# Two pre-layer-norm transformer layers with causal attention, circulant FFN and expert mixture

A Trainium2 kernel in raw Bass, and a series of changes to it. Each change is traced through the code, then its result is given.

`setup` loads the weights, builds the transposed and circulant matrices on Tensor, and fills the constant parts of the row buffers. For each layer, `prepare` normalises the tokens, projects Q, K and V, splits Q and K into three bf16 parts and stores them to DRAM. It also loads the first two groups as rows into `q_rows` and `k_rows`. `attention` loads the rest and runs scores and value products on one queue and exponentials and masks on two others, and `finish` adds the output projection and, in layer 0, the feed-forward step; `experts` closes layer 1. Inside a block the queues run in parallel and are ordered by semaphores, with the phase semaphores starting at 1, which `past` accounts for. The engines are joined where a block ends.

## The inputs

The reference program's inputs, by name, type and shape:

~~~text
L0_attn_x: float32 [4, 1024, 128]
L0_attn_W_qkv: float32 [384, 128]
L0_attn_W_out: float32 [128, 128]
L0_ffn_w_freq_real: float32 [128, 128]
L0_ffn_w_freq_imag: float32 [128, 128]
L0_ffn_bias: float32 [128]
L1_attn_Wq: float32 [8, 8]
L1_attn_Wk: float32 [8, 8]
L1_attn_Wv: float32 [8, 8]
L1_attn_Wu: float32 [128, 128]
L1_attn_bu: float32 [128]
L1_ffn_wg1: float32 [128, 32]
L1_ffn_bg1: float32 [32]
L1_ffn_wg2: float32 [32, 8]
L1_ffn_w_in: float32 [8, 128, 256]
L1_ffn_w_out: float32 [8, 256, 128]
~~~

## The kernel

This version passes the check below. Parts that the changes do not touch are left out, as marked.

~~~python
import numpy as np
import concourse.bass as bass
from concourse import mybir
from contextlib import ExitStack
FP32 = mybir.dt.float32
BF16 = mybir.dt.bfloat16
ALU = mybir.AluOpType
ACT = mybir.ActivationFunctionType
AX = mybir.AxisListType
B, T, D = 4, 1024, 128
HEADS = 16
DH = D // HEADS
P = 128
TT = T // P
NT = B * TT
E, HID, G = 8, 256, 32
HJ = HID // P
EPS = 1e-5
SCALE = (DH ** -0.5, D ** -0.5)
GH = 4
GROUPS = HEADS // GH
Q_PART = (0, 1, 2, 0, 1, 0)
K_PART = (0, 0, 0, 1, 1, 2)
PARTS = 3
SPLIT = DH * len(Q_PART)
SHIFT = 2
SHIFT_ROW = 96
TWO_ONES = 1.0 + 0x3F80 / 2 ** 23
LOW = -1.0e30
C_ID, C_COS, C_SIN, C_NSIN, C_TRI, C_HEAD, C_TIE, C_END = np.cumsum([0, P, P, P, P, 512, HEADS, 64])
BANK = 512
SCORE_BANKS = 4
OUT_BANK = 4
RING_BANK, RING_DEPTH = 5, 3
SCORE_BANKFULS = [[(4, 0, 0)], [(0, 0, 0), (2, 0, P)], [(5, 0, 0)], [(1, 0, 0), (5, 4, 2 * P)], [(6, 0, 0)],
                  [(3, 0, 0)], [(7, 0, 0)], [(4, 4, 0), (6, 4, P)], [(7, 4, 0)]]
SCORE_FILLS = [(hh, n) for hh in range(GH) for n in range(len(SCORE_BANKFULS))]
NF = len(SCORE_FILLS)
NEXT = 12
FIRST_SHIFT_AT = 2
SHIFT_AT = 5
def piece_is_full(i, k0):
    return i >= 4 and k0 == 0
def piece_width(i, k0):
    return BANK if piece_is_full(i, k0) else P * (i + 1 - k0)
STEP_UNITS = [
# ... lines 47 to 53 left out
STEPS = len(STEP_UNITS)
HALF_END = (1, 5)
UNITS = [len(x) for x in STEP_UNITS]
UNITS_PER_GROUP = sum(UNITS)
# ... lines 58 to 67 left out
def unit_number(g, s, u):
    return g * UNITS_PER_GROUP + sum(UNITS[:s]) + u
FIRST_SLOT = (0, 8, 4, 0, 4, 8)
SLOTS = 9
def prob_slot(s, u):
    return FIRST_SLOT[s] + u
# ... lines 74 to 77 left out
def value_pieces(s):
    return sorted({(kb, half) for unit in STEP_UNITS[s] for _, kb, half in unit})
def ring_of_group(g, last):
    def exists(group):
        return not last or group < GROUPS
# ... lines 83 to 145 left out
MASKED_STEPS = (0, 1, 4, 5)
def masked_number(g, s):
    return g * sum(UNITS[x] for x in MASKED_STEPS) + sum(UNITS[x] for x in MASKED_STEPS if x <= s)
LAG = 2
OUT_LAG = 2
COPY_BACK = 1
LAST_RING_SHARE = 0.85
VALUES_COST = 4
ORDER = {last: batch_order(last) for last in (False, True)}
RING = {last: [x for x in ORDER[last] if x[0] in ("score", "shift", "out")] for last in (False, True)}
FIRST = first_order()
FIRST_RING = [x for x in FIRST if x[0] in ("score", "shift")]
COPIES = {last: copies(ORDER[last]) for last in (False, True)}
RING_FIRST = len(FIRST_RING)
RING_BATCH = len(RING[False])
assert RING_BATCH % RING_DEPTH == 0
class Memory:
    def __init__(self, nc, ctx):
        def sb(name, shape, dt=FP32):
            return ctx.enter_context(nc.sbuf_tensor(name, shape, dt))
# ... lines 166 to 208 left out
        self.psum = ctx.enter_context(nc.psum_tensor("psum", [P, 8, BANK], FP32))
        self.q_dram = nc.dram_tensor("q_split", (HEADS, PARTS, DH, B * T), BF16, kind="Internal").ap()
        self.k_dram = nc.dram_tensor("k_split", (HEADS, PARTS, DH, B * T), BF16, kind="Internal").ap()
    def split(self, odd, n):
        att = self.att[:, :, :].rearrange("p (n t) d -> p n (t d)", t=TT)
        slot = 3 * odd + n // 2
        place = att[:, slot, :] if slot < B else self.probs[:, 6 + slot - B, :]
        return place.bitcast(BF16)[:, (n % 2) * T:(n % 2 + 1) * T]
Q0, K0, V0, O0, Q1, K1, V1, O1, CIRC = range(9)
def past(count):
    return count + 1
def stand(engine, semaphore, value, passed):
    engine.wait_ge(semaphore, past(value))
    engine.sem_inc(passed, 1)
PREPARE_SEMAPHORES = ("ln_step", "std_ready", "xn_ready", "turned", "xnt_ready", "q_made", "k_made", "v_made", "high_made",
                      "rest_made", "middle_made", "low_made", "v_copied", "stored")
ATTENTION_SEMAPHORES = ("ring_filled", "ring_read", "shift_ready", "shift_loaded", "rows_loaded0", "rows_loaded1",
                        "rows_loaded2", "rows_loaded3", "unit_filled", "exp_done", "masked", "values_done", "vg_ready",
                        "out_copied", "den_ready", "max_step")
FINISH_SEMAPHORES = ("att_moved", "att_turned", "att_t_ready", "att_made", "att_added", "ln_step", "std_ready", "xn_ready",
                     "xn_turned", "xnt_ready", "ffn_made", "bias_added", "ffn_added", "gate_hidden", "gate_gelu",
                     "logits_made")
EXPERT_SEMAPHORES = ("logits_moved", "gate_exp", "gate_step", "hidden_made", "gelu_done", "expert_made", "mixed", "stored")
def setup(nc, m, dram, sem, phase_semaphores):
    ident = m.const[:, C_ID:C_COS]
    cos, sin, nsin = (m.const[:, c:c + P] for c in (C_COS, C_SIN, C_NSIN))
    loaded, head_loaded, repeated, made, used, half, ready = (
        sem(n) for n in ("setup_loaded", "setup_w8_loaded", "setup_w8_repeated", "setup_psum", "setup_evacuated",
                         "setup_half", "setup_ready"))
    x_loaded, bias_loaded, own = sem("setup_x_loaded"), sem("setup_bias_loaded"), sem("setup_memset")
    with nc.Block() as block:
        @block.sync
        def _(sp):
            sp.dma_start(m.const[:, :], dram["consts"]).then_inc(loaded, 16)
            sp.dma_start(m.raw[:, 0:3, :], dram["L0_attn_W_qkv"].rearrange("(n o) c -> o n c", o=P)).then_inc(loaded, 16)
            sp.dma_start(m.raw[:, 3, :], dram["L0_attn_W_out"]).then_inc(loaded, 16)
            sp.dma_start(m.raw[:, 4, :], dram["L1_attn_Wu"]).then_inc(loaded, 16)
            sp.dma_start(m.raw[:, 5, :], dram["L0_ffn_w_freq_real"]).then_inc(loaded, 16)
            sp.dma_start(m.raw[:, 6, :], dram["L0_ffn_w_freq_imag"]).then_inc(loaded, 16)
            sp.dma_start(m.x[:, :, :], dram["L0_attn_x"].rearrange("b (t p) d -> p (b t) d", p=P)).then_inc(x_loaded, 16)
            sp.dma_start(m.w_in[:, :, :], dram["L1_ffn_w_in"].rearrange("e d h -> d e h")).then_inc(m.experts_loaded, 16)
            sp.dma_start(m.w_out[:, :, :, :], dram["L1_ffn_w_out"].rearrange("e (j h) d -> h e j d", h=P)).then_inc(m.experts_loaded, 16)
            for semaphore in phase_semaphores:
                sp.sem_inc(semaphore, 1)
            sp.wait_ge(x_loaded, 16)
        @block.scalar
        def _(act):
            for n, name in enumerate(("L1_attn_Wq", "L1_attn_Wk", "L1_attn_Wv")):
                act.dma_start(m.w8[:, n, :], dram[name]).then_inc(head_loaded, 16)
            act.dma_start(m.bias_ffn[:, :], dram["L0_ffn_bias"].rearrange("(a d) -> a d", a=1).broadcast_to([P, D])).then_inc(bias_loaded, 16)
            act.dma_start(m.bias_u[:, :], dram["L1_attn_bu"].rearrange("(a d) -> a d", a=1).broadcast_to([P, D])).then_inc(bias_loaded, 16)
            act.dma_start(m.wg1[:, :], dram["L1_ffn_wg1"]).then_inc(bias_loaded, 16)
            act.dma_start(m.bg1[:, :], dram["L1_ffn_bg1"].rearrange("(g a) -> g a", a=1)).then_inc(bias_loaded, 16)
            act.dma_start(m.wg2[:, :], dram["L1_ffn_wg2"]).then_inc(bias_loaded, 16)
            act.wait_ge(bias_loaded, 5 * 16)
        @block.gpsimd
        def _(pool):
            k_words = m.k_rows[:, :, :, :].rearrange("p g h t -> p (g h t)").bitcast(FP32)
            nc.gpsimd.memset(k_words[0:SHIFT_ROW, :], 0.0).then_inc(own, 1)
            nc.gpsimd.memset(k_words[SHIFT_ROW:P, :], TWO_ONES).then_inc(own, 1)
            pool.wait_ge(own, 2)
            nc.gpsimd.memset(m.vg[:, :, :, :, :], 0.0).then_inc(own, 1)
            nc.gpsimd.memset(m.eps[:, :], EPS).then_inc(own, 1)
            pool.wait_ge(own, 4)
            nc.gpsimd.memset(m.vg[:, :, :, :, DH:DH + 1], 1.0).then_inc(own, 1)
            pool.wait_ge(own, 5)
        @block.vector
        def _(dve):
            nc.vector.memset(m.q_rows[:, :, :, :].rearrange("p g h t -> p (g h t)").bitcast(FP32), 0.0).then_inc(ready, 1)
            dve.wait_ge(head_loaded, 3 * 16)
            for n in range(3):
                nc.vector.tensor_copy(m.w8r[:, n, :, :], m.w8[:, n, :].unsqueeze(1).broadcast_to([DH, HEADS, DH])).then_inc(repeated, 1)
            dve.wait_ge(loaded, 6 * 16)
            nc.vector.tensor_copy(m.ident_bf[:, :], ident).then_inc(ready, 1)
            dve.wait_ge(made, 1)
            nc.vector.tensor_copy(m.w[:, Q0:O0 + 1, :].rearrange("p a b -> p (a b)"), m.psum[:, 0, :]).then_inc(used, 1)
            dve.wait_ge(made, 2)
            for n in range(3):
                nc.vector.tensor_tensor(
                    m.w[:, Q1 + n, :].rearrange("p (h o) -> p h o", o=DH),
                    m.psum[:, 1, n * DH:(n + 1) * DH].unsqueeze(1).broadcast_to([P, HEADS, DH]),
                    m.const[:, C_HEAD:C_TIE].unsqueeze(2).broadcast_to([P, HEADS, DH]), ALU.mult).then_inc(used, 1)
            nc.vector.tensor_copy(m.w[:, O1, :], m.psum[:, 1, P:2 * P]).then_inc(used, 1)
            dve.wait_ge(made, 3)
            nc.vector.tensor_copy(m.dft[:, :, :].rearrange("p a b -> p (a b)"), m.psum[:, 2, 0:2 * P]).then_inc(half, 1)
            dve.wait_ge(made, 4)
            nc.vector.tensor_scalar(m.w[:, CIRC, :], m.psum[:, 3, 0:P], 1.0 / D, None, ALU.mult).then_inc(used, 1)
            dve.wait_ge(used, 6)
            dve.wait_ge(ready, 2)
        @block.tensor
        def _(pe):
            pe.wait_ge(loaded, 6 * 16)
            for n in range(4):
                last = nc.tensor.transpose(m.psum[:, 0, n * P:(n + 1) * P], m.raw[:, n, :], ident)
            last.then_inc(made, 1)
            pe.wait_ge(repeated, 3)
            for n in range(3):
                nc.tensor.matmul(m.psum[:, 1, n * DH:(n + 1) * DH], m.w8r[:, n, :, :].rearrange("o h c -> o (h c)"),
                                 ident[0:DH, 0:DH], start=True, stop=True)
            nc.tensor.transpose(m.psum[:, 1, P:2 * P], m.raw[:, 4, :], ident).then_inc(made, 1)
            real, imag = m.raw[:, 5, :], m.raw[:, 6, :]
            nc.tensor.matmul(m.psum[:, 2, 0:P], real, cos, start=True, stop=False)
            nc.tensor.matmul(m.psum[:, 2, 0:P], imag, sin, start=False, stop=True)
            nc.tensor.matmul(m.psum[:, 2, P:2 * P], imag, cos, start=True, stop=False)
            nc.tensor.matmul(m.psum[:, 2, P:2 * P], real, nsin, start=False, stop=True).then_inc(made, 1)
            pe.wait_ge(half, 1)
            nc.tensor.matmul(m.psum[:, 3, 0:P], m.dft[:, 0, :], cos, start=True, stop=False)
            nc.tensor.matmul(m.psum[:, 3, 0:P], m.dft[:, 1, :], nsin, start=False, stop=True).then_inc(made, 1)
def statistics(nc, m, t, step):
    nc.vector.bn_stats(m.stats[:, t, :], m.x[:, t, :]).then_inc(step, 1)
PAIR = 2 * TT
LN_STEPS = 2 * PAIR + 1
def deviations(nc, m, act, pair, step, std_ready):
    tiles = slice(pair * PAIR, (pair + 1) * PAIR)
    act.wait_ge(step, past(LN_STEPS * pair + 2 * PAIR))
    nc.scalar.activation(m.std[:, tiles], m.mv[:, tiles, 1], ACT.Sqrt, bias=m.eps[:, :]).then_inc(std_ready, 1)
def normalise(nc, m, dve, pair, step, std_ready, turned, xn_ready):
    tiles = slice(pair * PAIR, (pair + 1) * PAIR)
    stand(dve, step, LN_STEPS * pair + PAIR, m.passed)
    for t in range(pair * PAIR, (pair + 1) * PAIR):
        nc.vector.bn_aggr(m.mv[:, t, :], m.stats[:, t, :]).then_inc(step, 1)
    dve.wait_ge(std_ready, past(pair + 1))
    nc.vector.reciprocal(m.rstd[:, tiles], m.std[:, tiles]).then_inc(step, 1)
    dve.wait_ge(step, past(LN_STEPS * (pair + 1)))
    for b in (2 * pair, 2 * pair + 1):
        if pair > 0:
            dve.wait_ge(turned, past(2 * (b - 1)))
        for t in range(TT):
            n = b * TT + t
            last = nc.vector.tensor_scalar(m.xn2[:, b % 2, t, :], m.x[:, n, :], m.mv[:, n, 0:1], m.rstd[:, n:n + 1],
                                           ALU.subtract, ALU.mult)
        last.then_inc(xn_ready, 1)
def transposes(nc, m, pe, src, bank, turned):
    for half in (0, 1):
        for t in range(4):
            last = nc.tensor.transpose(m.psum[:, bank + half, t * P:(t + 1) * P], src(4 * half + t), m.const[:, C_ID:C_COS])
        last.then_inc(turned, 1)
def project_tokens(nc, m, src_t, weight, bank, made):
    for t in range(TT):
        last = nc.tensor.matmul(m.psum[:, bank + t // 4, (t % 4) * P:(t % 4 + 1) * P], src_t[:, t * P:(t + 1) * P],
                                weight, start=True, stop=True)
    last.then_inc(made, 1)
STORES = 2 * PARTS * 16
def prepare(nc, m, layer, sems, rows_loaded):
    wq, wk, wv = ((Q0, K0, V0), (Q1, K1, V1))[layer]
    (ln_step, std_ready, xn_ready, turned, xnt_ready, q_made, k_made, v_made, high_made, rest_made, middle_made, low_made,
     v_copied, stored) = sems
    scales = (SCALE[layer], 1.0)
    QB, KB, VB = 2, 4, 6
    made = (q_made, k_made)
    def bank_pair(bank):
        return m.psum[:, bank:bank + 2, :].rearrange("p a b -> p (a b)")
    with nc.Block() as block:
        @block.vector
        def _(dve):
            for pair in range(B // 2):
                for t in range(pair * PAIR, (pair + 1) * PAIR):
                    nc.vector.bn_stats(m.stats[:, t, :], m.x[:, t, :]).then_inc(ln_step, 1)
                normalise(nc, m, dve, pair, ln_step, std_ready, turned, xn_ready)
            with dve.Fori(0, B // 2) as i:
                for odd in (0, 1):
                    dve.wait_ge(low_made, past(4 * i + 2 * odd))
                    for n, bank in ((0, QB), (1, KB)):
                        dve.wait_ge(high_made, past(4 * i + 2 * odd + n + 1))
                        nc.vector.scalar_tensor_tensor(m.rest[:, n, :], bank_pair(bank), scales[n], m.split(odd, 3 * n),
                                                       ALU.mult, ALU.subtract).then_inc(rest_made, 1)
                    dve.wait_ge(stored, past(2 * STORES * i))
                    for n in (0, 1):
                        dve.wait_ge(middle_made, past(4 * i + 2 * odd + n + 1))
                        nc.vector.tensor_tensor(m.split(odd, 3 * n + 2), m.rest[:, n, :], m.split(odd, 3 * n + 1),
                                                ALU.subtract).then_inc(low_made, 1)
        @block.scalar
        def _(act):
            v = m.v[:, :, :].rearrange("p (i k t) d -> p i k (t d)", k=2, t=TT)
            def copy_transposes(i):
                act.wait_ge(v_made, past(2 * i))
                for odd in (0, 1):
                    for half in (0, 1):
                        act.wait_ge(turned, past(4 * i + 2 * odd + half + 1))
                        nc.scalar.activation(m.xn2_t[:, odd, half * BANK:(half + 1) * BANK], m.psum[:, half, :],
                                             ACT.Copy).then_inc(xnt_ready, 1)
            def parts(i):
                act.wait_ge(stored, past(2 * STORES * i))
                for odd in (0, 1):
                    for n, bank in ((0, QB), (1, KB)):
                        act.wait_ge(made[n], past(2 * i + odd + 1))
                        nc.scalar.activation(m.split(odd, 3 * n), bank_pair(bank), ACT.Copy, scale=scales[n]).then_inc(high_made, 1)
                    act.wait_ge(v_made, past(2 * i + odd + 1))
                    nc.scalar.activation(v[:, i, odd, :], bank_pair(VB), ACT.Copy).then_inc(v_copied, 1)
                    for n in (0, 1):
                        act.wait_ge(rest_made, past(4 * i + 2 * odd + n + 1))
                        nc.scalar.activation(m.split(odd, 3 * n + 1), m.rest[:, n, :], ACT.Copy).then_inc(middle_made, 1)
            deviations(nc, m, act, 0, ln_step, std_ready)
            copy_transposes(0)
            deviations(nc, m, act, 1, ln_step, std_ready)
            parts(0)
            copy_transposes(1)
            parts(1)
        @block.tensor
        def _(pe):
            with pe.Fori(0, B // 2) as i:
                for odd in (0, 1):
                    pe.wait_ge(xn_ready, past(2 * i + odd + 1))
                    pe.wait_ge(xnt_ready, past(4 * i + 2 * odd))
                    transposes(nc, m, pe, lambda t: m.xn2[:, odd, t, :], 0, turned)
                for odd in (0, 1):
                    pe.wait_ge(xnt_ready, past(4 * i + 2 * odd + 2))
                    for n, weight, bank in ((0, wq, QB), (1, wk, KB)):
                        pe.wait_ge(rest_made, past(4 * i + 2 * odd - 1 + n) if odd else past(4 * i))
                        for half in (0, 1):
                            last = nc.tensor.matmul(m.psum[:, bank + half, :], m.w[:, weight, :],
                                                    m.xn2_t[:, odd, half * BANK:(half + 1) * BANK], start=True, stop=True)
                        last.then_inc(made[n], 1)
                    pe.wait_ge(v_copied, past(2 * i + odd))
                    project_tokens(nc, m, m.xn2_t[:, odd, :], m.w[:, wv, :], VB, v_made)
        @block.sync
        def _(sp):
            dests = [d.rearrange("h r d (i k t) -> r i k h d t", k=2, t=T) for d in (m.q_dram, m.k_dram)]
            for i in range(B // 2):
                for odd in (0, 1):
                    for part, part_made in enumerate((high_made, middle_made, low_made)):
                        for n in (0, 1):
                            sp.wait_ge(part_made, past(4 * i + 2 * odd + n + 1))
                            sp.dma_start(dests[n][part, i, odd], m.split(odd, 3 * n + part)).then_inc(stored, 16)
                if i == 0:
                    sp.wait_ge(stored, past(2 * STORES))
                    for g in (0, 1):
                        load_rows(m, sp, g, 0, rows_loaded)
            if layer == 0:
                sp.wait_ge(m.experts_loaded, 2 * 16)
ROW_LOADS = (3 + len(K_PART)) * 16
def load_rows(m, engine, g, b, rows_loaded):
    src_q, src_k = (d.rearrange("(g h) r d (b t) -> g b r d h t", h=GH, b=B)[g % GROUPS, b] for d in (m.q_dram, m.k_dram))
    for first, count in ((0, 3), (3, 2), (5, 1)):
        engine.dma_start(m.q_rows[first * DH:(first + count) * DH, g % GROUPS, :, :],
                         src_q[0:count].rearrange("r d h t -> (r d) h t")).then_inc(rows_loaded[g % GROUPS], 16)
    for block, part in enumerate(K_PART):
        engine.dma_start(m.k_rows[block * DH:(block + 1) * DH, g % GROUPS, :, :],
                         src_k[part]).then_inc(rows_loaded[g % GROUPS], 16)
def attention(nc, m, layer, sems, stored):
    ring_filled, ring_read, shift_ready, shift_loaded = sems[0:4]
    rows_loaded = sems[4:4 + GROUPS]
    unit_filled, exp_done, masked, values_done, vg_ready, out_copied, den_ready, max_step = sems[4 + GROUPS:]
    UB = GROUPS * UNITS_PER_GROUP
    SB = GROUPS * STEPS
    MB = masked_number(GROUPS, -1)
# ... lines 455 to 466 left out
    with nc.Block() as block:
        @block.sync
        def _(sp):
            def store_shift(g, copied):
                sp.wait_ge(ring_read, past(copied))
                dst = m.q_rows[SHIFT_ROW:SHIFT_ROW + SHIFT, g % GROUPS, :, :].rearrange("s h (i t) -> s (h i) t", t=P)
                sp.dma_start(dst, m.shift_t[:, :]).then_inc(shift_loaded, 16)
            sp.wait_ge(stored, past(STORES * B))
            store_shift(0, FIRST_RING.index(("shift", 0)) + 1)
            def body(b, last):
                for g in range(GROUPS):
                    if not (last and g + 2 >= GROUPS):
                        sp.wait_ge(unit_filled, past(UB * b + UNITS_PER_GROUP * g))
                        load_rows(m, sp, g + 2, b + (g + 2) // GROUPS, rows_loaded)
                    if not (last and g + 1 >= GROUPS):
                        store_shift(g + 1, ring_count(b, RING[last].index(("shift", g + 1)) + 1))
            over_batches(sp, body)
            sp.wait_ge(shift_loaded, past(16 * B * GROUPS))
        @block.tensor
        def _(pe):
            def fill_ring(item, b, n):
# ... lines 488 to 491 left out
                if kind == "score":
                    hh, n_fill = item[2:]
                    buf = g % GROUPS
                    if (hh, n_fill) == (0, 0):
                        pe.wait_ge(rows_loaded[buf], past(ROW_LOADS * ((0 if b is None else b) + g // GROUPS + 1)))
                    for i, k0, col in SCORE_BANKFULS[n_fill]:
                        w = piece_width(i, k0)
# ... lines 499 to 571 left out
        def _(act):
            def exponential(unit, b):
                g, s, u = unit
                n = unit_number(g, s, u)
                act.wait_ge(unit_filled, past(UB * b + n + 1))
                if u == 0:
                    act.wait_ge(values_done, past(SB * b + steps_before_slot(g, s)))
                nc.scalar.activation(m.probs[:, prob_slot(s, u), :],
                                     m.psum[:, 2 * (n % 2):2 * (n % 2) + 2, :].rearrange("p a b -> p (a b)"),
                                     ACT.Exp).then_inc(exp_done, 1)
            for unit in units_of(FIRST):
                exponential(unit, 0)
            def body(b, last):
                def copy_out(g, half):
                    act.wait_ge(values_done, past(SB * b + STEPS * g + HALF_END[half] + 1))
                    if g > 0:
                        act.wait_ge(ring_filled, past(ring_count(b, RING[last].index(("out", g - 1, half)) + 1)))
                    nc.scalar.activation(m.out_t[:, half * BANK:(half + 1) * BANK], m.psum[:, OUT_BANK, :], ACT.Copy).then_inc(out_copied, 1)
                for unit in units_of(ORDER[last]):
                    exponential(unit, b)
                    for (g, half), after in COPIES[last].items():
                        if after == unit:
                            copy_out(g, half)
                for (g, half), after in COPIES[last].items():
                    if after is None:
                        copy_out(g, half)
            over_batches(act, body)
        @block.gpsimd
        def _(pool):
            v = m.v[:, :, :].rearrange("p (b t) (g h d) -> p b g t h d", b=B, g=GROUPS, h=GH)
            def lay_values(g, b):
                nc.gpsimd.tensor_copy(m.vg[:, g % 2, :, :, 0:DH], v[:, b + g // GROUPS, g % GROUPS]).then_inc(vg_ready, 1)
            lay_values(0, 0)
            if layer == 1:
                nc.gpsimd.tensor_tensor(m.x[:, :, :], m.x[:, :, :], m.bias_u[:, :].unsqueeze(1).broadcast_to([P, NT, D]), ALU.add)
            def mask(unit, b):
                g, s, u = unit
                tiles = [col for _, kb, half, col in columns(STEP_UNITS[s][u]) if kb // 4 == half]
                if not tiles:
                    return
                stand(pool, exp_done, UB * b + unit_number(g, s, u) + 1, m.passed)
                probs = m.probs[:, prob_slot(s, u), :]
                if len(tiles) == GH:
                    tiled = [probs.rearrange("p (n c) -> p n c", n=GH)[:, :, 0:P]]
                else:
                    tiled = [probs.rearrange("p (n c) -> p n c", n=2)[:, :, 0:P], probs[:, T - P:T].unsqueeze(1)]
                assert [n * T // GH for n in range(GH)] == tiles or tiles == [0, BANK, T - P]
                for tile in tiled:
                    done = nc.gpsimd.affine_select(out=tile, in_=tile, compare_op=ALU.is_ge, fill=0.0, base=0,
                                                   pattern=[[0, tile.shape[1]], [1, P]], channel_multiplier=-1)
                done.then_inc(masked, 1)
            for unit in units_of(FIRST):
                mask(unit, 0)
            def body(b, last):
                for unit in units_of(ORDER[last]):
                    mask(unit, b)
                    g = unit[0]
                    if unit[1:] == (3, 0) and not (last and g + 1 >= GROUPS):
                        pool.wait_ge(values_done, past(SB * b + STEPS * g))
                        lay_values(g + 1, b)
            over_batches(pool, body)
        @block.vector
        def _(dve):
            def take(item, b, n):
                kind, g = item[0], item[1]
                bank = ring_bank(b, n)
                if kind == "score":
# ... lines 639 to 654 left out
                    if (hh, n_fill) == SCORE_FILLS[-1]:
                        dve.wait_ge(ring_read, past(ring_count(b, n) + 1))
                        late = m.max_a[:, g % 2, :, 4:TT]
                        nc.vector.tensor_tensor(late, late, m.max_b[:, g % 2, :, 4:TT], ALU.max).then_inc(max_step, 1)
                        dve.wait_ge(max_step, past(2 * group_count(b, g) + 1))
                        flat = m.max_a[:, g % 2, :, :]
                        nc.vector.tensor_scalar(m.shift[:, 0, :, :], flat, -1.0, None, ALU.mult).then_inc(max_step, 1)
                        dve.wait_ge(max_step, past(2 * group_count(b, g) + 2))
                        nc.vector.scalar_tensor_tensor(m.shift[:, 1, :, :], flat, -1.0, m.shift[:, 0, :, :],
                                                       ALU.mult, ALU.subtract).then_inc(shift_ready, 1)
                elif kind == "shift":
                    dve.wait_ge(ring_filled, past(ring_count(b, n) + 1))
# ... lines 667 to 669 left out
                else:
# ... lines 671 to 677 left out
                    nc.vector.tensor_tensor(att, outs[:, :, :, 0:DH], rden.unsqueeze(3).broadcast_to([P, 4, GH, DH]),
                                            ALU.mult).then_inc(ring_read, 1)
            for n, item in enumerate(FIRST_RING):
                take(item, None, n)
# ... lines 682 to 685 left out
def finish(nc, m, layer, sems):
# ... lines 687 to 690 left out
    TURNED, MADE = (0, 2), (4, 6)
    HIDDEN = (6, TURNED[1])
    gate_g = m.xn2_t[0:G, :, :]
    x = m.x[:, :, :].rearrange("p (b f t) d -> p b f (t d)", b=B, f=2)
    with nc.Block() as block:
        @block.tensor
        def _(pe):
            with pe.Fori(0, B // 2) as i:
                for odd in (0, 1):
                    pe.wait_ge(att_moved, past(2 * i + odd + 1))
                    pe.wait_ge(att_t_ready, past(4 * i))
                    transposes(nc, m, pe, lambda t: m.att2[:, odd, t, :], TURNED[odd], att_turned)
                for odd in (0, 1):
                    pe.wait_ge(att_t_ready, past(4 * i + 2 * odd + 2))
                    pe.wait_ge(att_added, past(4 * i))
                    project_tokens(nc, m, m.att2_t[:, odd, :], m.w[:, wo, :], MADE[odd], att_made)
            logits = m.psum[:, LOGITS, 0:NT * E].rearrange("p (i k t e) -> p i k t e", k=2, t=TT, e=E)
            with pe.Fori(0, B // 2) as i:
                if moe:
                    pe.wait_ge(gate_gelu, past(2 * i))
                for odd in (0, 1):
                    pe.wait_ge(xn_ready, past(2 * i + odd + 1))
                    pe.wait_ge(xnt_ready, past(4 * i))
                    transposes(nc, m, pe, lambda t: m.xn2[:, odd, t, :], TURNED[odd], xn_turned)
                pe.wait_ge(att_added, past(2 * B))
                if not moe:
                    for odd in (0, 1):
                        pe.wait_ge(xnt_ready, past(4 * i + 2 * odd + 2))
                        pe.wait_ge(ffn_added, past(4 * i))
                        project_tokens(nc, m, m.xn2_t[:, odd, :], m.w[:, CIRC, :], MADE[odd], ffn_made)
                else:
                    xn_t = m.xn_t_all.rearrange("p (i k) c -> p i k c", k=2)
                    pe.wait_ge(xnt_ready, past(4 * i + 4))
                    for odd in (0, 1):
                        for half in (0, 1):
                            last = nc.tensor.matmul(m.psum[0:G, HIDDEN[odd] + half, :], m.wg1[:, :],
                                                    xn_t[:, i, odd, half * BANK:(half + 1) * BANK], start=True, stop=True)
                        last.then_inc(gate_hidden, 1)
                    for odd in (0, 1):
                        pe.wait_ge(gate_gelu, past(2 * i + odd + 1))
                        for t in range(TT):
                            last = nc.tensor.matmul(logits[:, i, odd, t, :], gate_g[:, odd, t * P:(t + 1) * P], m.wg2[:, :],
                                                    start=True, stop=True)
                        last.then_inc(logits_made, 1)
        @block.scalar
        def _(act):
            def copy_transposes(i, to, turned, ready):
                for odd in (0, 1):
                    for half in (0, 1):
                        act.wait_ge(turned, past(4 * i + 2 * odd + half + 1))
                        nc.scalar.activation(to(odd)[:, half * BANK:(half + 1) * BANK], m.psum[:, TURNED[odd] + half, :],
                                             ACT.Copy).then_inc(ready, 1)
            with act.Fori(0, B // 2) as i:
                act.wait_ge(att_made, past(2 * i))
                copy_transposes(i, lambda odd: m.att2_t[:, odd, :], att_turned, att_t_ready)
            deviations(nc, m, act, 0, ln_step, std_ready)
            for i in range(B // 2):
                if not moe:
                    act.wait_ge(ffn_made, past(2 * i))
                    copy_transposes(i, lambda odd: m.xn2_t[:, odd, :], xn_turned, xnt_ready)
                else:
                    copy_transposes(i, lambda odd: m.xn_t_all[:, 2 * i + odd, :], xn_turned, xnt_ready)
                if i == 0:
                    deviations(nc, m, act, 1, ln_step, std_ready)
                if moe:
                    for odd in (0, 1):
                        act.wait_ge(gate_hidden, past(2 * i + odd + 1))
                        act.wait_ge(logits_made, past(2 * i))
                        nc.scalar.activation(gate_g[:, odd, :], m.psum[0:G, HIDDEN[odd]:HIDDEN[odd] + 2, :].rearrange("p a b -> p (a b)"),
                                             ACT.Gelu, bias=m.bg1[:, :]).then_inc(gate_gelu, 1)
        @block.gpsimd
        def _(pool):
            att = m.att[:, :, :].rearrange("p (i k t) d -> p i k t d", k=2, t=TT)
            with pool.Fori(0, B // 2) as i:
                for odd in (0, 1):
                    stand(pool, att_turned, 4 * i, m.passed)
                    nc.gpsimd.tensor_copy(m.att2[:, odd, :, :], att[:, i, odd, :, :]).then_inc(att_moved, 1)
            if not moe:
                for b in range(B):
                    pool.wait_ge(xn_ready, past(b + 1))
                    tokens = m.x[:, b * TT:(b + 1) * TT, :]
                    nc.gpsimd.tensor_tensor(tokens, tokens, m.bias_ffn[:, :].unsqueeze(1).broadcast_to([P, TT, D]),
                                            ALU.add).then_inc(bias_added, 1)
        @block.vector
        def _(dve):
            for pair in range(B // 2):
                for b in (2 * pair, 2 * pair + 1):
                    dve.wait_ge(att_made, past(b + 1))
                    for half in (0, 1):
                        nc.vector.tensor_tensor(x[:, b, half, :], x[:, b, half, :], m.psum[:, MADE[b % 2] + half, :],
                                                ALU.add).then_inc(att_added, 1)
                    stand(dve, att_added, 2 * b + 2, m.passed)
                    for t in range(b * TT, (b + 1) * TT):
                        nc.vector.bn_stats(m.stats[:, t, :], m.x[:, t, :]).then_inc(ln_step, 1)
                normalise(nc, m, dve, pair, ln_step, std_ready, xn_turned, xn_ready)
            if not moe:
                for b in range(B):
                    dve.wait_ge(ffn_made, past(b + 1))
                    dve.wait_ge(bias_added, past(b + 1))
                    for half in (0, 1):
                        nc.vector.tensor_tensor(x[:, b, half, :], x[:, b, half, :], m.psum[:, MADE[b % 2] + half, :],
                                                ALU.add).then_inc(ffn_added, 1)
LOGITS = 4
def experts(nc, m, out, sems):
    logits_moved, gate_exp, gate_step, hidden_made, gelu_done, expert_made, mixed, stored = sems
    GELUS = E * HJ
    gate = m.gate
    def over_batches(engine, body):
        with engine.Fori(0, B - 1) as b:
            body(b, False)
        body(B - 1, True)
    with nc.Block() as block:
        @block.tensor
        def _(pe):
            def hidden(b, e):
                for j in range(HJ):
                    if e > 0:
                        pe.wait_ge(gelu_done, past(GELUS * b + HJ * (e - 1) + j + 1))
                    for half in (0, 1):
                        last = nc.tensor.matmul(m.psum[:, 2 * j + half, :], m.w_in[:, e % E, j * P:(j + 1) * P],
                                                m.xn_t_all[:, b + e // E, half * BANK:(half + 1) * BANK], start=True, stop=True)
                    last.then_inc(hidden_made, 1)
            def expert(b, e):
                bank = 4 + 2 * (e % 2)
                pe.wait_ge(gelu_done, past(GELUS * b + HJ * (e + 1)))
                pe.wait_ge(logits_moved, past(1))
                pe.wait_ge(mixed, past(E * b + e))
                for t in range(TT):
                    for j in range(HJ):
                        last = nc.tensor.matmul(m.psum[:, bank + t // 4, (t % 4) * P:(t % 4 + 1) * P],
                                                m.hidden[:, 2 * (e % 2) + j, t * P:(t + 1) * P], m.w_out[:, e, j, :],
                                                start=(j == 0), stop=(j == HJ - 1))
                last.then_inc(expert_made, 1)
            hidden(0, 0)
            def body(b, last):
                for e in range(E):
                    if not (last and e == E - 1):
                        hidden(b, e + 1)
                    expert(b, e)
            over_batches(pe, body)
        @block.scalar
        def _(act):
            def gelu(b, e):
                for j in range(HJ):
                    act.wait_ge(hidden_made, past(GELUS * b + HJ * e + j + 1))
                    if e > 0:
                        act.wait_ge(expert_made, past(E * b + e - 1))
                    nc.scalar.activation(m.hidden[:, 2 * (e % 2) + j, :], m.psum[:, 2 * j:2 * j + 2, :].rearrange("p a b -> p (a b)"),
                                         ACT.Gelu).then_inc(gelu_done, 1)
            act.wait_ge(logits_moved, past(1))
            nc.scalar.activation(gate[:, 1, :], gate[:, 0, :], ACT.Exp).then_inc(gate_exp, 1)
            gelu(0, 0)
            def body(b, last):
                for e in range(E):
                    if not (last and e == E - 1):
                        gelu(b, e + 1)
            over_batches(act, body)
        @block.vector
        def _(dve):
            xt = m.x[:, :, :].rearrange("p (b t) d -> p b t d", b=B)
            top = gate[:, 3, :].rearrange("p (b t e) -> p b t e", b=B, e=E)
            steps = [0]
            def step(instruction):
                steps[0] += 1
                instruction.then_inc(gate_step, 1)
# ... lines 856 to 861 left out
            step(nc.vector.tensor_reduce(m.gate_col[:, 0, :], logits, axis=AX.X, op=ALU.max))
            nc.vector.tensor_tensor(by_tile(gate[:, 0, :]), logits, over(m.gate_col[:, 0, :]), ALU.subtract).then_inc(logits_moved, 1)
            dve.wait_ge(gate_exp, past(1))
            step(nc.vector.tensor_reduce(m.gate_col[:, 1, :], by_tile(gate[:, 1, :]), axis=AX.X, op=ALU.add))
# ... lines 866 to 877 left out
            step(nc.vector.tensor_reduce(gate[:, 0, :], m.gate_pairs[:, 0, :, :], axis=AX.X, op=ALU.add))
            nc.vector.scalar_tensor_tensor(gate[:, 3, :], gate[:, 0, :], 2.0, gate[:, 2, :], ALU.is_lt, ALU.mult).then_inc(mixed, 1)
            with dve.Fori(0, B) as b:
                for e in range(E):
                    dve.wait_ge(expert_made, past(E * b + e + 1))
                    dve.wait_ge(mixed, past(E * b + e + 1))
                    bank = 4 + 2 * (e % 2)
                    for t in range(TT):
                        last = nc.vector.scalar_tensor_tensor(
                            xt[:, b, t, :], m.psum[:, bank + t // 4, (t % 4) * P:(t % 4 + 1) * P],
                            top[:, b, t, e:e + 1], xt[:, b, t, :], ALU.mult, ALU.add)
                    last.then_inc(mixed, 1)
        @block.sync
        def _(sp):
            with sp.Fori(0, B) as b:
                sp.wait_ge(mixed, past(E * b + E + 1))
                sp.dma_start(out.rearrange("b (t p) d -> b p t d", p=P)[b],
                             m.x[:, :, :].rearrange("p (b t) d -> p b t d", b=B)[:, b]).then_inc(stored, 16)
            sp.wait_ge(stored, past(16 * B))
def preln_two_layers(nc, dram, out):
    with ExitStack() as ctx:
        def sem(name):
            return ctx.enter_context(nc.semaphore(name))
        m = Memory(nc, ctx)
        m.passed = sem("passed")
        m.experts_loaded = sem("experts_loaded")
        prep, att, fin = ([[sem(f"{kind}{layer}_{name}") for name in names] for layer in (0, 1)] for kind, names in
                          (("prep", PREPARE_SEMAPHORES), ("att", ATTENTION_SEMAPHORES), ("fin", FINISH_SEMAPHORES)))
        moe = [sem(f"moe_{name}") for name in EXPERT_SEMAPHORES]
        rows_loaded = [att[layer][4:4 + GROUPS] for layer in (0, 1)]
        setup(nc, m, dram, sem, [semaphore for phase in prep + att + fin + [moe] for semaphore in phase])
        for layer in (0, 1):
            prepare(nc, m, layer, prep[layer], rows_loaded[layer])
            attention(nc, m, layer, att[layer], prep[layer][-1])
            finish(nc, m, layer, fin[layer])
        experts(nc, m, out, moe)
def constants():
    n = np.arange(P)
    angle = 2.0 * np.pi * ((n[:, None] * n[None, :]) % P) / P
# ... lines 917 to 920 left out
    e = np.arange(E)
    tie = np.broadcast_to((e[None, :] < e[:, None]).reshape(1, E * E), (P, E * E))
    return np.concatenate([np.eye(P), cos, sin, -sin, tri, head, tie], axis=1).astype(np.float32)
INPUTS = ["L0_attn_x", "L0_attn_W_qkv", "L0_attn_W_out", "L0_ffn_w_freq_real", "L0_ffn_w_freq_imag", "L0_ffn_bias",
          "L1_attn_Wq", "L1_attn_Wk", "L1_attn_Wv", "L1_attn_Wu", "L1_attn_bu", "L1_ffn_wg1", "L1_ffn_bg1",
          "L1_ffn_wg2", "L1_ffn_w_in", "L1_ffn_w_out"]
def kernel(**inputs):
    import concourse.bacc as bacc
# ... lines 929 to 931 left out
    for name in INPUTS:
        a = np.ascontiguousarray(inputs[name])
        arrays[f"in_{name}"] = a
        dram[name] = nc.dram_tensor(f"in_{name}", a.shape, mybir.dt.from_np(a.dtype), kind="ExternalInput").ap()
    arrays["in_consts"] = constants()
    dram["consts"] = nc.dram_tensor("in_consts", arrays["in_consts"].shape, FP32, kind="ExternalInput").ap()
    out = nc.dram_tensor("out", (B, T, D), FP32, kind="ExternalOutput").ap()
# ... lines 939 to 942 left out
~~~

## The check

Each version is built for the chip and then run in the instruction-level simulator with its race detector on. The run must end, and the outputs must be finite and agree with the reference within bounds. A version can fail by a data race (a PSUM bank conflict among them), a semaphore race, a deadlock, NaN or inf, wrong values, a read of memory that it has not written, or a refusal by the build. The simulator fills memory that was never written with NaN and refuses most reads of bytes that still belong to an earlier tile.

## Change 1, to the kernel above

~~~diff
--- before.py
+++ after.py
@@ -294,7 +294,7 @@
             dve.wait_ge(made, 4)
             nc.vector.tensor_scalar(m.w[:, CIRC, :], m.psum[:, 3, 0:P], 1.0 / D, None, ALU.mult).then_inc(used, 1)
             dve.wait_ge(used, 6)
-            dve.wait_ge(ready, 2)
+            dve.wait_ge(ready, 1)
         @block.tensor
         def _(pe):
             pe.wait_ge(loaded, 6 * 16)
~~~

The change lowers the last wait of the Vector block in `setup` from `ready` at 2 to `ready` at 1. Two things are to be checked: whether the copy into `ident_bf` is still known to be complete before anything in a later block reads it, and whether the memset of `q_rows` is complete before the row loads write that buffer.

`ready` receives two increments on the Vector queue, first from the `q_rows` memset and then from the copy into `m.ident_bf`. After that copy the same queue issues six instructions that increment `used`: the bank 0 copy, three `tensor_tensor`, the `O1` copy and the `CIRC` scaling. `dve.wait_ge(used, 6)` still needs all six. The Trainium skill's page "PSUM — Partial Sum Buffer" states that the Vector queue is strict FIFO, and here six later instructions have finished, so the copy before them has too. Tensor's first wait in `prepare` is on `xn_ready`, which Vector increments only after leaving `setup`, so the copy is complete for later blocks.

The memset is first on its queue, so `ready` at 1 is its own increment. The row loads stand behind `sp.wait_ge(stored, past(2 * STORES))`, which is 193: the initial 1 plus twelve stores of 16. Four of those stores wait for `low_made`, up to `past(4)`, which Vector increments in `prepare`. The loads therefore write `q_rows` after the memset.

Verdict: it passes the check.

Result: the version passed the check.

## Change 2, on top of change 1

~~~diff
--- before.py
+++ after.py
@@ -263,18 +263,13 @@
             act.wait_ge(bias_loaded, 5 * 16)
         @block.gpsimd
         def _(pool):
-            k_words = m.k_rows[:, :, :, :].rearrange("p g h t -> p (g h t)").bitcast(FP32)
-            nc.gpsimd.memset(k_words[0:SHIFT_ROW, :], 0.0).then_inc(own, 1)
-            nc.gpsimd.memset(k_words[SHIFT_ROW:P, :], TWO_ONES).then_inc(own, 1)
-            pool.wait_ge(own, 2)
             nc.gpsimd.memset(m.vg[:, :, :, :, :], 0.0).then_inc(own, 1)
             nc.gpsimd.memset(m.eps[:, :], EPS).then_inc(own, 1)
-            pool.wait_ge(own, 4)
+            pool.wait_ge(own, 2)
             nc.gpsimd.memset(m.vg[:, :, :, :, DH:DH + 1], 1.0).then_inc(own, 1)
-            pool.wait_ge(own, 5)
+            pool.wait_ge(own, 3)
         @block.vector
         def _(dve):
-            nc.vector.memset(m.q_rows[:, :, :, :].rearrange("p g h t -> p (g h t)").bitcast(FP32), 0.0).then_inc(ready, 1)
             dve.wait_ge(head_loaded, 3 * 16)
             for n in range(3):
                 nc.vector.tensor_copy(m.w8r[:, n, :, :], m.w8[:, n, :].unsqueeze(1).broadcast_to([DH, HEADS, DH])).then_inc(repeated, 1)
@@ -421,6 +416,14 @@
                         last.then_inc(made[n], 1)
                     pe.wait_ge(v_copied, past(2 * i + odd))
                     project_tokens(nc, m, m.xn2_t[:, odd, :], m.w[:, wv, :], VB, v_made)
+        @block.gpsimd
+        def _(pool):
+            if layer == 0:
+                q_words, k_words = (rows[:, :, :, :].rearrange("p g h t -> p (g h t)").bitcast(FP32) for rows in (m.q_rows, m.k_rows))
+                nc.gpsimd.memset(q_words, 0.0).then_inc(m.rows_set, 1)
+                pool.wait_ge(m.rows_set, 1)
+                nc.gpsimd.memset(k_words[0:SHIFT_ROW, :], 0.0).then_inc(m.rows_set, 1)
+                nc.gpsimd.memset(k_words[SHIFT_ROW:P, :], TWO_ONES).then_inc(m.rows_set, 1)
         @block.sync
         def _(sp):
             dests = [d.rearrange("h r d (i k t) -> r i k h d t", k=2, t=T) for d in (m.q_dram, m.k_dram)]
@@ -901,6 +904,7 @@
         m = Memory(nc, ctx)
         m.passed = sem("passed")
         m.experts_loaded = sem("experts_loaded")
+        m.rows_set = sem("rows_set")
         prep, att, fin = ([[sem(f"{kind}{layer}_{name}") for name in names] for layer in (0, 1)] for kind, names in
                           (("prep", PREPARE_SEMAPHORES), ("att", ATTENTION_SEMAPHORES), ("fin", FINISH_SEMAPHORES)))
         moe = [sem(f"moe_{name}") for name in EXPERT_SEMAPHORES]
~~~

The change moves the memsets of `q_rows` and `k_rows` from `setup` to a GpSimd block in layer 0's `prepare`, counted by the new `rows_set`. Two things are to be checked: whether the lowered waits on `own` and the wait on `ready` at 1 cover the instructions left in `setup`, and whether the first `load_rows` on the sync queue is ordered after all three memsets.

In `setup` GpSimd now increments `own` three times. `pool.wait_ge(own, 2)` finishes `vg` and `eps` before the ones overwrite a column of `vg`, and `pool.wait_ge(own, 3)` finishes that column. `ready` keeps one increment, from the `ident_bf` copy, against a wait at 1. The waits left in `setup` hold.

In `prepare` GpSimd issues `nc.gpsimd.memset(q_words, 0.0).then_inc(m.rows_set, 1)` and then the two `k_words` memsets. The sync queue, in the same block, reaches `load_rows` behind `sp.wait_ge(stored, past(2 * STORES))`. That 193 comes from twelve stores, which wait on `high_made`, `middle_made` and `low_made`, made by Scalar and Vector. The only wait on `rows_set` is GpSimd's own, at 1.

The first DMA of `load_rows` writes partitions 0 to 23 of `q_rows`, bytes that the memset also writes, and nothing orders the two. Zeros can land on loaded rows: a data race. The `k_rows` loads have the same fault, but `load_rows` issues its three `q_rows` loads first.

Verdict: it fails with a data race.

Result: the version failed with a data race.

~~~text
RaceCondition: Single-core race (core 0)
WRITE(q_rows) without proper synchronization with prior op WRITE(q_rows) which is Pool instruction #8, but this WRITE is only synchronized with Pool instructions through #7. The current op is SDMA packets on HWDGE queue of SP (qSPDynamicHW) engines 0,1,2,3,4,5,6,7,8,9,10,11 (#21 on engine 0).
Prior Instruction I-537 :  PL Memset out=[dt.float32@q_rows_set:[[8192, 128], [1, 8192]]] mode=Const constant=0  update:S[rows_set]++1
Current Instruction I-568 :  SP DMACopy wait:S[prep0_stored]>=193 out=[dt.bfloat16@q_rows_set:[[16384, 24], [1024, 4], [1, 1024]]] in=[dt.bfloat16@q_split_set:[[4096, 24], [98304, 4], [1, 1024]]] queue=qSPDynamicHW mode=Copy oob_is_err=True cce_op=AluOpType.bypass single_packet=False ant_dge_precooked=True  update:S[att0_rows_loaded0]+=16
~~~

## Change 3, on top of change 1

~~~diff
--- before.py
+++ after.py
@@ -421,6 +421,14 @@
                         last.then_inc(made[n], 1)
                     pe.wait_ge(v_copied, past(2 * i + odd))
                     project_tokens(nc, m, m.xn2_t[:, odd, :], m.w[:, wv, :], VB, v_made)
+        @block.gpsimd
+        def _(pool):
+            if layer == 0:
+                q_words, k_words = (rows[:, :, :, :].rearrange("p g h t -> p (g h t)").bitcast(FP32) for rows in (m.q_rows, m.k_rows))
+                nc.gpsimd.memset(q_words, 0.0).then_inc(m.rows_set, 1)
+                pool.wait_ge(m.rows_set, 1)
+                nc.gpsimd.memset(k_words[0:SHIFT_ROW, :], 0.0).then_inc(m.rows_set, 1)
+                nc.gpsimd.memset(k_words[SHIFT_ROW:P, :], TWO_ONES).then_inc(m.rows_set, 1)
         @block.sync
         def _(sp):
             dests = [d.rearrange("h r d (i k t) -> r i k h d t", k=2, t=T) for d in (m.q_dram, m.k_dram)]
@@ -432,6 +440,7 @@
                             sp.dma_start(dests[n][part, i, odd], m.split(odd, 3 * n + part)).then_inc(stored, 16)
                 if i == 0:
                     sp.wait_ge(stored, past(2 * STORES))
+                    sp.wait_ge(m.rows_set, 3)
                     for g in (0, 1):
                         load_rows(m, sp, g, 0, rows_loaded)
             if layer == 0:
@@ -901,6 +910,7 @@
         m = Memory(nc, ctx)
         m.passed = sem("passed")
         m.experts_loaded = sem("experts_loaded")
+        m.rows_set = sem("rows_set")
         prep, att, fin = ([[sem(f"{kind}{layer}_{name}") for name in names] for layer in (0, 1)] for kind, names in
                           (("prep", PREPARE_SEMAPHORES), ("att", ATTENTION_SEMAPHORES), ("fin", FINISH_SEMAPHORES)))
         moe = [sem(f"moe_{name}") for name in EXPERT_SEMAPHORES]
~~~

The change repeats the memsets of `q_rows` and `k_rows` on GpSimd in layer 0's `prepare` and makes the sync queue wait for `rows_set` at 3 before `load_rows`. Two things are to be checked: whether `rows_set` at 3 proves all three memsets complete and can be met in both layers, and whether the memsets in `setup` are complete before the new ones write the same bytes.

`rows_set` is not in the list of phase semaphores given to `setup`, so it starts at 0. It gains one per memset, three in all, under `if layer == 0:`, so the value 3 needs every memset finished. `sp.wait_ge(m.rows_set, 3)` stands just before `load_rows`. In layer 1 the count still stands at 3 and the wait passes at once. On GpSimd, `pool.wait_ge(m.rows_set, 1)` finishes the 128-partition memset before the other two start, and those cover partitions 0 to 95 and 96 to 127, which do not meet.

The old `k_rows` memsets ran on GpSimd, which passed `pool.wait_ge(own, 2)` and `pool.wait_ge(own, 5)` before leaving `setup`. The old `q_rows` memset ran on Vector, which passed `dve.wait_ge(ready, 1)`, that memset's own increment. The block's end joins the engines: the kernel relies on it where `bn_stats` in `prepare` reads `m.x`, whose load only the sync queue awaited. Both old writes are finished before the new ones begin.

Verdict: it passes the check.

Result: the version passed the check.

## Change 4, on top of change 3

~~~diff
--- before.py
+++ after.py
@@ -263,18 +263,13 @@
             act.wait_ge(bias_loaded, 5 * 16)
         @block.gpsimd
         def _(pool):
-            k_words = m.k_rows[:, :, :, :].rearrange("p g h t -> p (g h t)").bitcast(FP32)
-            nc.gpsimd.memset(k_words[0:SHIFT_ROW, :], 0.0).then_inc(own, 1)
-            nc.gpsimd.memset(k_words[SHIFT_ROW:P, :], TWO_ONES).then_inc(own, 1)
-            pool.wait_ge(own, 2)
             nc.gpsimd.memset(m.vg[:, :, :, :, :], 0.0).then_inc(own, 1)
             nc.gpsimd.memset(m.eps[:, :], EPS).then_inc(own, 1)
-            pool.wait_ge(own, 4)
+            pool.wait_ge(own, 2)
             nc.gpsimd.memset(m.vg[:, :, :, :, DH:DH + 1], 1.0).then_inc(own, 1)
-            pool.wait_ge(own, 5)
+            pool.wait_ge(own, 3)
         @block.vector
         def _(dve):
-            nc.vector.memset(m.q_rows[:, :, :, :].rearrange("p g h t -> p (g h t)").bitcast(FP32), 0.0).then_inc(ready, 1)
             dve.wait_ge(head_loaded, 3 * 16)
             for n in range(3):
                 nc.vector.tensor_copy(m.w8r[:, n, :, :], m.w8[:, n, :].unsqueeze(1).broadcast_to([DH, HEADS, DH])).then_inc(repeated, 1)
~~~

The change deletes the memsets of `q_rows` and `k_rows` from `setup`, leaving those in `prepare`, and lowers the waits on `own` to match. Two things are to be checked: whether `own` at 2 and 3 and `ready` at 1 cover every instruction left in `setup` that needs them, and whether every access to `q_rows` and `k_rows` comes after the memsets in `prepare`.

GpSimd's `setup` block holds three memsets, each adding 1 to `own`. `pool.wait_ge(own, 2)` completes `vg` and `eps`, so the ones written to column `DH:DH + 1` land on finished zeros, and `pool.wait_ge(own, 3)` completes them. `ready` has a single increment, from the `ident_bf` copy, and `dve.wait_ge(ready, 1)` now names exactly that copy. Every wait can be met and covers its instruction.

The first `load_rows` stands on the sync queue behind `sp.wait_ge(m.rows_set, 3)`, and 3 is the sum of the three memsets' increments. The later `load_rows` and `store_shift` calls in `attention` sit on the same queue, past that wait. Tensor reads the rows behind `pe.wait_ge(rows_loaded[buf], ...)`, whose first value is `past(ROW_LOADS)`, 1 plus nine loads of 16, or 145. Those loads were issued after the memsets finished, so the rows that no load covers, such as `k_rows` from `SHIFT_ROW` up, also hold their constants. Between the memsets, `pool.wait_ge(m.rows_set, 1)` separates the first from the two on disjoint partitions.

Verdict: it passes the check.

Result: the version passed the check.

## Change 5, on top of change 3

~~~diff
--- before.py
+++ after.py
@@ -246,8 +246,6 @@
             sp.dma_start(m.raw[:, 5, :], dram["L0_ffn_w_freq_real"]).then_inc(loaded, 16)
             sp.dma_start(m.raw[:, 6, :], dram["L0_ffn_w_freq_imag"]).then_inc(loaded, 16)
             sp.dma_start(m.x[:, :, :], dram["L0_attn_x"].rearrange("b (t p) d -> p (b t) d", p=P)).then_inc(x_loaded, 16)
-            sp.dma_start(m.w_in[:, :, :], dram["L1_ffn_w_in"].rearrange("e d h -> d e h")).then_inc(m.experts_loaded, 16)
-            sp.dma_start(m.w_out[:, :, :, :], dram["L1_ffn_w_out"].rearrange("e (j h) d -> h e j d", h=P)).then_inc(m.experts_loaded, 16)
             for semaphore in phase_semaphores:
                 sp.sem_inc(semaphore, 1)
             sp.wait_ge(x_loaded, 16)
@@ -255,26 +253,20 @@
         def _(act):
             for n, name in enumerate(("L1_attn_Wq", "L1_attn_Wk", "L1_attn_Wv")):
                 act.dma_start(m.w8[:, n, :], dram[name]).then_inc(head_loaded, 16)
-            act.dma_start(m.bias_ffn[:, :], dram["L0_ffn_bias"].rearrange("(a d) -> a d", a=1).broadcast_to([P, D])).then_inc(bias_loaded, 16)
-            act.dma_start(m.bias_u[:, :], dram["L1_attn_bu"].rearrange("(a d) -> a d", a=1).broadcast_to([P, D])).then_inc(bias_loaded, 16)
-            act.dma_start(m.wg1[:, :], dram["L1_ffn_wg1"]).then_inc(bias_loaded, 16)
-            act.dma_start(m.bg1[:, :], dram["L1_ffn_bg1"].rearrange("(g a) -> g a", a=1)).then_inc(bias_loaded, 16)
-            act.dma_start(m.wg2[:, :], dram["L1_ffn_wg2"]).then_inc(bias_loaded, 16)
-            act.wait_ge(bias_loaded, 5 * 16)
+            act.dma_start(m.bias_ffn[:, :], dram["L0_ffn_bias"].rearrange("(a d) -> a d", a=1).broadcast_to([P, D])).then_inc(m.late_loaded, 16)
+            act.dma_start(m.bias_u[:, :], dram["L1_attn_bu"].rearrange("(a d) -> a d", a=1).broadcast_to([P, D])).then_inc(m.late_loaded, 16)
+            act.dma_start(m.wg1[:, :], dram["L1_ffn_wg1"]).then_inc(m.late_loaded, 16)
+            act.dma_start(m.bg1[:, :], dram["L1_ffn_bg1"].rearrange("(g a) -> g a", a=1)).then_inc(m.late_loaded, 16)
+            act.dma_start(m.wg2[:, :], dram["L1_ffn_wg2"]).then_inc(m.late_loaded, 16)
         @block.gpsimd
         def _(pool):
-            k_words = m.k_rows[:, :, :, :].rearrange("p g h t -> p (g h t)").bitcast(FP32)
-            nc.gpsimd.memset(k_words[0:SHIFT_ROW, :], 0.0).then_inc(own, 1)
-            nc.gpsimd.memset(k_words[SHIFT_ROW:P, :], TWO_ONES).then_inc(own, 1)
-            pool.wait_ge(own, 2)
             nc.gpsimd.memset(m.vg[:, :, :, :, :], 0.0).then_inc(own, 1)
             nc.gpsimd.memset(m.eps[:, :], EPS).then_inc(own, 1)
-            pool.wait_ge(own, 4)
+            pool.wait_ge(own, 2)
             nc.gpsimd.memset(m.vg[:, :, :, :, DH:DH + 1], 1.0).then_inc(own, 1)
-            pool.wait_ge(own, 5)
+            pool.wait_ge(own, 3)
         @block.vector
         def _(dve):
-            nc.vector.memset(m.q_rows[:, :, :, :].rearrange("p g h t -> p (g h t)").bitcast(FP32), 0.0).then_inc(ready, 1)
             dve.wait_ge(head_loaded, 3 * 16)
             for n in range(3):
                 nc.vector.tensor_copy(m.w8r[:, n, :, :], m.w8[:, n, :].unsqueeze(1).broadcast_to([DH, HEADS, DH])).then_inc(repeated, 1)
@@ -349,7 +341,7 @@
                                 weight, start=True, stop=True)
     last.then_inc(made, 1)
 STORES = 2 * PARTS * 16
-def prepare(nc, m, layer, sems, rows_loaded):
+def prepare(nc, m, layer, dram, sems, rows_loaded):
     wq, wk, wv = ((Q0, K0, V0), (Q1, K1, V1))[layer]
     (ln_step, std_ready, xn_ready, turned, xnt_ready, q_made, k_made, v_made, high_made, rest_made, middle_made, low_made,
      v_copied, stored) = sems
@@ -431,6 +423,9 @@
                 nc.gpsimd.memset(k_words[SHIFT_ROW:P, :], TWO_ONES).then_inc(m.rows_set, 1)
         @block.sync
         def _(sp):
+            if layer == 0:
+                sp.dma_start(m.w_in[:, :, :], dram["L1_ffn_w_in"].rearrange("e d h -> d e h")).then_inc(m.late_loaded, 16)
+                sp.dma_start(m.w_out[:, :, :, :], dram["L1_ffn_w_out"].rearrange("e (j h) d -> h e j d", h=P)).then_inc(m.late_loaded, 16)
             dests = [d.rearrange("h r d (i k t) -> r i k h d t", k=2, t=T) for d in (m.q_dram, m.k_dram)]
             for i in range(B // 2):
                 for odd in (0, 1):
@@ -444,7 +439,7 @@
                     for g in (0, 1):
                         load_rows(m, sp, g, 0, rows_loaded)
             if layer == 0:
-                sp.wait_ge(m.experts_loaded, 2 * 16)
+                sp.wait_ge(m.late_loaded, (2 + 5) * 16)
 ROW_LOADS = (3 + len(K_PART)) * 16
 def load_rows(m, engine, g, b, rows_loaded):
     src_q, src_k = (d.rearrange("(g h) r d (b t) -> g b r d h t", h=GH, b=B)[g % GROUPS, b] for d in (m.q_dram, m.k_dram))
@@ -909,7 +904,7 @@
             return ctx.enter_context(nc.semaphore(name))
         m = Memory(nc, ctx)
         m.passed = sem("passed")
-        m.experts_loaded = sem("experts_loaded")
+        m.late_loaded = sem("late_loaded")
         m.rows_set = sem("rows_set")
         prep, att, fin = ([[sem(f"{kind}{layer}_{name}") for name in names] for layer in (0, 1)] for kind, names in
                           (("prep", PREPARE_SEMAPHORES), ("att", ATTENTION_SEMAPHORES), ("fin", FINISH_SEMAPHORES)))
@@ -917,7 +912,7 @@
         rows_loaded = [att[layer][4:4 + GROUPS] for layer in (0, 1)]
         setup(nc, m, dram, sem, [semaphore for phase in prep + att + fin + [moe] for semaphore in phase])
         for layer in (0, 1):
-            prepare(nc, m, layer, prep[layer], rows_loaded[layer])
+            prepare(nc, m, layer, dram, prep[layer], rows_loaded[layer])
             attention(nc, m, layer, att[layer], prep[layer][-1])
             finish(nc, m, layer, fin[layer])
         experts(nc, m, out, moe)
~~~

The change deletes the row memsets from `setup`, issues the expert weight loads in `prepare`, and counts them and the bias and gate loads on `late_loaded`. Two things are to be checked: whether the waits left in `setup` match the increments left there, with `bias_loaded` allocated but unused, and whether `late_loaded` at `(2 + 5) * 16` proves all seven loads landed before their first readers.

In `setup`, `own` gets three increments against waits at 2 and 3, and `ready` gets one, from the `ident_bf` copy, against a wait at 1. `loaded` still has six loads against `6 * 16`, `head_loaded` three against `3 * 16`, and `x_loaded` one against 16. `bias_loaded` lost its five increments together with `act.wait_ge(bias_loaded, 5 * 16)`, so no queue depends on it. The waits match.

`late_loaded` starts at 0 and gets five loads from Scalar in `setup` and two from sync in layer 0's `prepare`, 112 in all. The Trainium skill's page "DMA: Bandwidth & Descriptors" states that only the full count proves landed data, and `(2 + 5) * 16` is that full sum. Sync waits for it before layer 0's `prepare` ends. The readers are in later blocks: `bias_ffn` in layer 0's `finish`, `bias_u` in layer 1's `attention`, the gate weights in layer 1's `finish`, `w_in` and `w_out` in `experts`. The block's end joins the engines, as `experts` already required for `experts_loaded`.

Verdict: it passes the check.

Result: the version passed the check.

## Change 6, on top of change 3

~~~diff
--- before.py
+++ after.py
@@ -235,7 +235,7 @@
     loaded, head_loaded, repeated, made, used, half, ready = (
         sem(n) for n in ("setup_loaded", "setup_w8_loaded", "setup_w8_repeated", "setup_psum", "setup_evacuated",
                          "setup_half", "setup_ready"))
-    x_loaded, bias_loaded, own = sem("setup_x_loaded"), sem("setup_bias_loaded"), sem("setup_memset")
+    x_loaded, own = sem("setup_x_loaded"), sem("setup_memset")
     with nc.Block() as block:
         @block.sync
         def _(sp):
@@ -246,8 +246,6 @@
             sp.dma_start(m.raw[:, 5, :], dram["L0_ffn_w_freq_real"]).then_inc(loaded, 16)
             sp.dma_start(m.raw[:, 6, :], dram["L0_ffn_w_freq_imag"]).then_inc(loaded, 16)
             sp.dma_start(m.x[:, :, :], dram["L0_attn_x"].rearrange("b (t p) d -> p (b t) d", p=P)).then_inc(x_loaded, 16)
-            sp.dma_start(m.w_in[:, :, :], dram["L1_ffn_w_in"].rearrange("e d h -> d e h")).then_inc(m.experts_loaded, 16)
-            sp.dma_start(m.w_out[:, :, :, :], dram["L1_ffn_w_out"].rearrange("e (j h) d -> h e j d", h=P)).then_inc(m.experts_loaded, 16)
             for semaphore in phase_semaphores:
                 sp.sem_inc(semaphore, 1)
             sp.wait_ge(x_loaded, 16)
@@ -255,26 +253,20 @@
         def _(act):
             for n, name in enumerate(("L1_attn_Wq", "L1_attn_Wk", "L1_attn_Wv")):
                 act.dma_start(m.w8[:, n, :], dram[name]).then_inc(head_loaded, 16)
-            act.dma_start(m.bias_ffn[:, :], dram["L0_ffn_bias"].rearrange("(a d) -> a d", a=1).broadcast_to([P, D])).then_inc(bias_loaded, 16)
-            act.dma_start(m.bias_u[:, :], dram["L1_attn_bu"].rearrange("(a d) -> a d", a=1).broadcast_to([P, D])).then_inc(bias_loaded, 16)
-            act.dma_start(m.wg1[:, :], dram["L1_ffn_wg1"]).then_inc(bias_loaded, 16)
-            act.dma_start(m.bg1[:, :], dram["L1_ffn_bg1"].rearrange("(g a) -> g a", a=1)).then_inc(bias_loaded, 16)
-            act.dma_start(m.wg2[:, :], dram["L1_ffn_wg2"]).then_inc(bias_loaded, 16)
-            act.wait_ge(bias_loaded, 5 * 16)
+            act.dma_start(m.bias_ffn[:, :], dram["L0_ffn_bias"].rearrange("(a d) -> a d", a=1).broadcast_to([P, D])).then_inc(m.late_loaded, 16)
+            act.dma_start(m.bias_u[:, :], dram["L1_attn_bu"].rearrange("(a d) -> a d", a=1).broadcast_to([P, D])).then_inc(m.late_loaded, 16)
+            act.dma_start(m.wg1[:, :], dram["L1_ffn_wg1"]).then_inc(m.late_loaded, 16)
+            act.dma_start(m.bg1[:, :], dram["L1_ffn_bg1"].rearrange("(g a) -> g a", a=1)).then_inc(m.late_loaded, 16)
+            act.dma_start(m.wg2[:, :], dram["L1_ffn_wg2"]).then_inc(m.late_loaded, 16)
         @block.gpsimd
         def _(pool):
-            k_words = m.k_rows[:, :, :, :].rearrange("p g h t -> p (g h t)").bitcast(FP32)
-            nc.gpsimd.memset(k_words[0:SHIFT_ROW, :], 0.0).then_inc(own, 1)
-            nc.gpsimd.memset(k_words[SHIFT_ROW:P, :], TWO_ONES).then_inc(own, 1)
-            pool.wait_ge(own, 2)
             nc.gpsimd.memset(m.vg[:, :, :, :, :], 0.0).then_inc(own, 1)
             nc.gpsimd.memset(m.eps[:, :], EPS).then_inc(own, 1)
-            pool.wait_ge(own, 4)
+            pool.wait_ge(own, 2)
             nc.gpsimd.memset(m.vg[:, :, :, :, DH:DH + 1], 1.0).then_inc(own, 1)
-            pool.wait_ge(own, 5)
+            pool.wait_ge(own, 3)
         @block.vector
         def _(dve):
-            nc.vector.memset(m.q_rows[:, :, :, :].rearrange("p g h t -> p (g h t)").bitcast(FP32), 0.0).then_inc(ready, 1)
             dve.wait_ge(head_loaded, 3 * 16)
             for n in range(3):
                 nc.vector.tensor_copy(m.w8r[:, n, :, :], m.w8[:, n, :].unsqueeze(1).broadcast_to([DH, HEADS, DH])).then_inc(repeated, 1)
@@ -349,7 +341,7 @@
                                 weight, start=True, stop=True)
     last.then_inc(made, 1)
 STORES = 2 * PARTS * 16
-def prepare(nc, m, layer, sems, rows_loaded):
+def prepare(nc, m, layer, dram, sems, rows_loaded):
     wq, wk, wv = ((Q0, K0, V0), (Q1, K1, V1))[layer]
     (ln_step, std_ready, xn_ready, turned, xnt_ready, q_made, k_made, v_made, high_made, rest_made, middle_made, low_made,
      v_copied, stored) = sems
@@ -431,6 +423,9 @@
                 nc.gpsimd.memset(k_words[SHIFT_ROW:P, :], TWO_ONES).then_inc(m.rows_set, 1)
         @block.sync
         def _(sp):
+            if layer == 0:
+                sp.dma_start(m.w_in[:, :, :], dram["L1_ffn_w_in"].rearrange("e d h -> d e h")).then_inc(m.late_loaded, 16)
+                sp.dma_start(m.w_out[:, :, :, :], dram["L1_ffn_w_out"].rearrange("e (j h) d -> h e j d", h=P)).then_inc(m.late_loaded, 16)
             dests = [d.rearrange("h r d (i k t) -> r i k h d t", k=2, t=T) for d in (m.q_dram, m.k_dram)]
             for i in range(B // 2):
                 for odd in (0, 1):
@@ -444,7 +439,7 @@
                     for g in (0, 1):
                         load_rows(m, sp, g, 0, rows_loaded)
             if layer == 0:
-                sp.wait_ge(m.experts_loaded, 2 * 16)
+                sp.wait_ge(m.late_loaded, (2 + 5) * 16)
 ROW_LOADS = (3 + len(K_PART)) * 16
 def load_rows(m, engine, g, b, rows_loaded):
     src_q, src_k = (d.rearrange("(g h) r d (b t) -> g b r d h t", h=GH, b=B)[g % GROUPS, b] for d in (m.q_dram, m.k_dram))
@@ -909,7 +904,7 @@
             return ctx.enter_context(nc.semaphore(name))
         m = Memory(nc, ctx)
         m.passed = sem("passed")
-        m.experts_loaded = sem("experts_loaded")
+        m.late_loaded = sem("late_loaded")
         m.rows_set = sem("rows_set")
         prep, att, fin = ([[sem(f"{kind}{layer}_{name}") for name in names] for layer in (0, 1)] for kind, names in
                           (("prep", PREPARE_SEMAPHORES), ("att", ATTENTION_SEMAPHORES), ("fin", FINISH_SEMAPHORES)))
@@ -917,7 +912,7 @@
         rows_loaded = [att[layer][4:4 + GROUPS] for layer in (0, 1)]
         setup(nc, m, dram, sem, [semaphore for phase in prep + att + fin + [moe] for semaphore in phase])
         for layer in (0, 1):
-            prepare(nc, m, layer, prep[layer], rows_loaded[layer])
+            prepare(nc, m, layer, dram, prep[layer], rows_loaded[layer])
             attention(nc, m, layer, att[layer], prep[layer][-1])
             finish(nc, m, layer, fin[layer])
         experts(nc, m, out, moe)
~~~

The change deletes the row memsets and `bias_loaded` from `setup`, issues the expert weight loads in `prepare`, and counts seven late loads on `late_loaded`. Two things are to be checked: whether the one wait on `late_loaded` precedes every reader of `bias_ffn`, `bias_u`, `wg1`, `bg1`, `wg2`, `w_in` and `w_out`, and whether the waits on `own`, `ready` and `rows_set` cover the remaining memsets and copies.

Seven DMAs increment `late_loaded` by 16: five on Scalar in `setup` and, in layer 0's `prepare`, `w_in` and `w_out` on sync. The semaphore is outside the list that `setup` raises by 1, so 112 is its whole sum, and `sp.wait_ge(m.late_loaded, (2 + 5) * 16)` needs every load landed. That wait closes sync's part of layer 0's `prepare`, and the end of the block joins the engines; `bn_stats` already relies on such a join to read `m.x`, awaited only by sync. `bias_ffn` is read in layer 0's `finish`, `bias_u` in layer 1's `attention`, `wg1`, `bg1` and `wg2` in layer 1's `finish`, `w_in` and `w_out` in `experts`. All lie behind it. The name `bias_loaded` goes together with its increments and its wait.

`own` reaches 3 with waits at 2 and 3, so `vg` is zeroed before its ones are written. `ready` reaches 1 through the `ident_bf` copy, which is what its wait asks. `rows_set` reaches 3 through the three memsets, and sync waits for 3 before `load_rows`.

Verdict: it passes the check.

Result: the version passed the check.
